# A change to a kernel

A Trainium2 kernel in Tile for eight cores. Each change is traced through the code before it is run; then its result is given, and at the end why.

## The inputs

From the reference program:

~~~python
kernel_name = 'mk_prb_d1_jaxref_r4_a6d52a'
~~~

The reference program's inputs, by name, type and shape, before any split over the cores:

~~~text
L0_attn_x: bfloat16 [1, 4096, 256]
L0_attn_Wq: bfloat16 [256, 256]
L0_attn_bq: bfloat16 [256]
L0_attn_Wk: bfloat16 [256, 256]
L0_attn_bk: bfloat16 [256]
L0_attn_Wv: bfloat16 [256, 256]
L0_attn_bv: bfloat16 [256]
L0_attn_Wo: bfloat16 [256, 256]
L0_attn_bo: bfloat16 [256]
L0_attn_gamma: bfloat16 [256]
L0_attn_beta: bfloat16 [256]
L0_attn_W1: bfloat16 [256, 1024]
L0_attn_b1: bfloat16 [1024]
L0_attn_W2: bfloat16 [1024, 256]
L0_attn_b2: bfloat16 [256]
L0_ffn_gate_w: bfloat16 [8, 256]
L0_ffn_gate_b: bfloat16 [8]
L0_ffn_up_w: bfloat16 [8, 816, 256]
L0_ffn_up_b: bfloat16 [8, 816]
L0_ffn_gp_w: bfloat16 [8, 816, 256]
L0_ffn_gp_b: bfloat16 [8, 816]
L0_ffn_down_w: bfloat16 [8, 256, 816]
L0_ffn_down_b: bfloat16 [8, 256]
~~~

## The kernel

This version passes the check below. Lines that stand in the diff are not repeated here, as marked.

~~~python
import concourse.bass as bass
from concourse import mybir
from concourse.dve_ops import TENSOR_MUL_SAT
FP = mybir.dt.float32
BF = mybir.dt.bfloat16
I32 = mybir.dt.int32
I16 = mybir.dt.int16
U32 = mybir.dt.uint32
ACT = mybir.ActivationFunctionType
ALU = mybir.AluOpType
AX = mybir.AxisListType
ENG = mybir.EngineType
NEG = -1e30
BIG = 3.0e38
def input_shard_spec():
    return {}
def kernel(tc, ins, outs):
    nc = tc.nc
    x = ins["L0_attn_x"][0]
    out = outs[0][0]
    D, T, E, F, FF = 256, 512, 8, 816, 1024
    scale = 32.0 ** -0.5
    why = "the core index is in range(8)"
# ... lines 24 to 34 stand in the diff
        lstart = nc.s_assert_within(pid_s * T - (pid_s > 0) * 64, 0, 4032, skip_runtime_bounds_check_because=why)
        rstart = nc.s_assert_within(pid_s * T + T - (pid_s > 6) * 64, 0, 4032, skip_runtime_bounds_check_because=why)
        nc.sync.dma_start(out=own[:], in_=x[bass.ds(pid_s * T, T), :].rearrange("(t p) d -> p t d", p=128))
# ... lines 38 to 168 stand in the diff
            for c0, c1 in ((0, 512), (512, 640)):
# ... lines 170 to 199 stand in the diff
        top = cp.tile([128, 4, 8], FP, name="top")
# ... lines 201 to 221 stand in the diff
        L = cp.tile([128, 2, 4, E], FP, name="L")
        i8 = iota8[:].broadcast_to([128, 4, E])
        for r in range(2):
            ir = idf[:, :, r:r + 1].broadcast_to([128, 4, E])
            nc.vector.tensor_tensor(out=M[:, r], in0=i8, in1=ir, op=ALU.is_equal)
            nc.vector.tensor_tensor(out=L[:, r], in0=i8, in1=ir, op=ALU.is_gt)
# ... lines 228 to 240 stand in the diff
        cnt = cp.tile([128, 2, E], I32, name="cnt")
        nc.vector.tensor_scalar(cnt[:, 0, :], p2[:, 0:E], 1.0, None, ALU.max)
        nc.vector.tensor_copy(cnt[:, 1, :], p2[:, E:2 * E])
        pos = cp.tile([128, 4, E], FP, name="pos")
        posl = cp.tile([128, 4, E], FP, name="posl")
        nc.vector.tensor_copy(pos[:], pos_ps)
        nc.vector.tensor_tensor(out=posl[:], in0=pos[:], in1=sel[:, 0], op=ALU.mult)
# ... lines 248 to 263 stand in the diff
                if et == ENG.PE:
                    eng.move_shape([eng.shape_register(8 + e)], [[(0, n)]])
                if et == ENG.Activation:
                    eng.move_shape([eng.shape_register(8 + e)], [[(1, n), (512, 7)]])
        def pe(ap, e):
            return ap.shape_from_register(nc.tensor.shape_register(e))
        def ac(ap, e):
            return ap.shape_from_register(nc.scalar.shape_register(e))
# ... lines 272 to 405 stand in the diff
            for c in range(4):
# ... lines 407 to 429 stand in the diff
~~~

## The check

Each version is built for the chip and then run in the instruction-level simulator with its race detector on. The run must end, and the outputs must be finite and agree with the reference within bounds. A version can fail by a data race, a semaphore race, a deadlock, NaN or inf, wrong values, a read of memory that it has not written, or a refusal by the build. The simulator fills memory that was never written with NaN and refuses most reads of bytes that still belong to an earlier tile. Tile gives a tile its slot at its first write; tiles of one tag take their slots in the order in which the code first writes them, while other ready work may be reordered; a deadlock over slots is found when the kernel is built.

## Change 1, to the kernel above

~~~diff
--- before.py
+++ after.py
@@ -24,11 +24,18 @@
     with tc.sbuf_pool(name="const", bufs=1) as cp, \
          tc.sbuf_pool(name="work", bufs=2) as wp, \
          tc.psum_pool(name="psS", bufs=2) as psS, \
+         tc.psum_pool(name="psA", bufs=2) as psA, \
          tc.psum_pool(name="psM", bufs=4) as psM:
-        def ps():
-            return psM.tile([128, 512], FP, name="mm", tag="mm")
-        def psb():
-            return psM.tile([128, 1024], BF, name="mmb", tag="mm")
+        def ps(pool=psM):
+            return pool.tile([128, 512], FP, name="mm", tag="mm")
+        def psb(pool=psM):
+            return pool.tile([128, 1024], BF, name="mmb", tag="mm")
+        ident = cp.tile([128, 128], BF, name="ident")
+        nc.gpsimd.memset(ident[:], 0.0)
+        nc.gpsimd.affine_select(out=ident[:], in_=ident[:], compare_op=ALU.not_equal, fill=1.0,
+                                base=0, pattern=[[-1, 128]], channel_multiplier=1)
+        mhalf = cp.tile([128, 8], FP, name="mhalf")
+        nc.gpsimd.memset(mhalf[:], -0.5)
         pid_s = nc.sync.partition_id()
         own = cp.tile([128, 4, D], BF, name="x_own")
         halo = cp.tile([128, D], BF, name="x_halo")
@@ -38,131 +45,130 @@
         nc.sync.dma_start(out=halo[0:64, :], in_=x[bass.ds(lstart, 64), :])
         nc.sync.dma_start(out=halo[64:128, :], in_=x[bass.ds(rstart, 64), :])
         W = {}
-        for n in ("Wk", "Wq", "Wv", "Wo"):
+        def load_w(n):
             W[n] = cp.tile([128, 2, D], BF, name=n)
             nc.sync.dma_start(out=W[n][:], in_=ins["L0_attn_" + n][:, :].rearrange("(k p) n -> p k n", p=128))
-        wq, wk, wv, wo = W["Wq"], W["Wk"], W["Wv"], W["Wo"]
+        for n in ("Wk", "Wq", "Wv"):
+            load_w(n)
         w1 = cp.tile([128, 2, FF], BF, name="w1")
         w2 = cp.tile([128, 8, D], BF, name="w2")
-        RQ, RK, RV, RG, RB, R1, RD, RGW, RGP = 0, 2, 4, 6, 8, 10, 18, 34, 50
-        brow = cp.tile([128, 128], BF, name="brow")
-        nc.gpsimd.memset(brow[:], 0.0)
-        def row(eng, at, n, src):
-            eng.dma_start(out=brow[at:at + n, :], in_=src)
         two = "(a b) -> a b"
-        row(nc.scalar, RQ, 2, ins["L0_attn_bq"][:].rearrange(two, b=128))
-        row(nc.scalar, RK, 2, ins["L0_attn_bk"][:].rearrange(two, b=128))
-        row(nc.scalar, RGW, 16, ins["L0_ffn_gate_w"][:, :].rearrange("e (k b) -> (e k) b", b=128))
-        row(nc.scalar, RV, 2, ins["L0_attn_bv"][:].rearrange(two, b=128))
-        row(nc.gpsimd, RG, 2, ins["L0_attn_gamma"][:].rearrange(two, b=128))
-        row(nc.gpsimd, RB, 2, ins["L0_attn_beta"][:].rearrange(two, b=128))
-        row(nc.gpsimd, R1, 8, ins["L0_attn_b1"][:].rearrange(two, b=128))
-        row(nc.gpsimd, RD, 16, ins["L0_ffn_down_b"][:, :].rearrange("e (k b) -> (e k) b", b=128))
-        gpb, upb = ins["L0_ffn_gp_b"], ins["L0_ffn_up_b"]
-        row(nc.gpsimd, RGP, 48, gpb[:, 0:768].rearrange("e (m b) -> e m b", b=128))
-        row(nc.gpsimd, RGP + 48, 8, gpb[:, 688:816])
-        ubr = cp.tile([128, F], BF, name="ubr")
-        nc.gpsimd.memset(ubr[:], 0.0)
-        nc.gpsimd.dma_start(out=ubr[0:E, :], in_=upb[:, :])
-        bc = cp.tile([128, 4, D], BF, name="bc")
-        for i, n in enumerate(("gamma", "beta", "b2", "bo")):
-            nc.gpsimd.dma_start(out=bc[:, i, :], in_=ins["L0_attn_" + n][None, :].broadcast_to([128, D]))
+        RQ, RK, RV, RGW, NA = 0, 2, 4, 6, 22
+        rowa = cp.tile([NA, 128], BF, name="rowa")
+        for at, n, src in ((RGW, 16, ins["L0_ffn_gate_w"][:, :].rearrange("e (k b) -> (e k) b", b=128)),
+                           (RK, 2, ins["L0_attn_bk"][:].rearrange(two, b=128)),
+                           (RQ, 2, ins["L0_attn_bq"][:].rearrange(two, b=128)),
+                           (RV, 2, ins["L0_attn_bv"][:].rearrange(two, b=128))):
+            nc.scalar.dma_start(out=rowa[at:at + n, :], in_=src)
         gbb = cp.tile([128, 1, E], BF, name="gbb")
         nc.scalar.dma_start(out=gbb[:, 0, :], in_=ins["L0_ffn_gate_b"][None, :].broadcast_to([128, E]))
         gT, uT, dT = [], [], []
+        dL = cp.tile([128, E, D], BF, name="dL")
         for e in range(E):
             g = cp.tile([128, 2, F], BF, name=f"gT{e}")
             u = cp.tile([128, 2, F], BF, name=f"uT{e}")
-            d = cp.tile([128, 7, D], BF, name=f"dT{e}")
+            d = cp.tile([128, 6, D], BF, name=f"dT{e}")
             nc.sync.dma_start_transpose(out=g[:], in_=ins["L0_ffn_gp_w"][e])
             nc.sync.dma_start_transpose(out=u[:], in_=ins["L0_ffn_up_w"][e])
-            nc.sync.dma_start_transpose(out=d[:, 0:6, :], in_=ins["L0_ffn_down_w"][e][:, 0:768])
-            nc.sync.dma_start_transpose(out=d[:, 6:7, :], in_=ins["L0_ffn_down_w"][e][:, 688:816])
-            nc.gpsimd.memset(d[0:80, 6, :], 0.0)
+            if e == 0:
+                load_w("Wo")
+                nc.sync.dma_start_transpose(out=dL[:].rearrange("p e d -> p (e d)").rearrange("p (o n) -> p o n", o=1),
+                                            in_=ins["L0_ffn_down_w"][:, :, 688:816].rearrange("e d f -> (e d) f"))
+            nc.sync.dma_start_transpose(out=d[:], in_=ins["L0_ffn_down_w"][e][:, 0:768])
             gT.append(g); uT.append(u); dT.append(d)
-            if e == 0:
+            if e == 1:
                 nc.sync.dma_start(out=w1[:], in_=ins["L0_attn_W1"][:, :].rearrange("(k p) n -> p k n", p=128))
                 nc.sync.dma_start(out=w2[:], in_=ins["L0_attn_W2"][:, :].rearrange("(k p) n -> p k n", p=128))
-        ident = cp.tile([128, 128], BF, name="ident")
-        nc.gpsimd.memset(ident[:], 0.0)
-        nc.gpsimd.affine_select(out=ident[:], in_=ident[:], compare_op=ALU.not_equal, fill=1.0,
-                                base=0, pattern=[[-1, 128]], channel_multiplier=1)
+        wq, wk, wv, wo = W["Wq"], W["Wk"], W["Wv"], W["Wo"]
+        def down_w(e, m, k):
+            return dT[e][:, m, k * 128:(k + 1) * 128] if m < 6 else dL[:, e, k * 128:(k + 1) * 128]
         ones = cp.tile([128, 128], BF, name="ones")
-        nc.gpsimd.memset(ones[:], 1.0)
+        nc.vector.memset(ones[:], 1.0)
         zero = cp.tile([128, 128], BF, name="zero")
-        nc.gpsimd.memset(zero[:], 0.0)
-        mhalf = cp.tile([128, 8], FP, name="mhalf")
-        nc.gpsimd.memset(mhalf[:], -0.5)
+        nc.vector.memset(zero[:], 0.0)
         tri = cp.tile([128, 128], BF, name="tri")
-        nc.gpsimd.memset(tri[:], 1.0)
-        nc.gpsimd.affine_select(out=tri[:], in_=tri[:], compare_op=ALU.is_ge, fill=0.0,
-                                base=0, pattern=[[1, 128]], channel_multiplier=-1)
+        nc.vector.memset(tri[:], 1.0)
         masks = cp.tile([128, 3, 256], BF, name="masks")
-        nc.gpsimd.memset(masks[:], 0.0)
+        nc.vector.memset(masks[:], 0.0)
+        tab = cp.tile([128, 9, 64], BF, name="tab")
+        nc.vector.memset(tab[:], 0.0)
+        nc.vector.memset(tab[:, 0, :], NEG)
+        nc.vector.memset(tab[:, 8, :], NEG)
+        last = cp.tile([128, 1], FP, name="last")
+        nc.vector.memset(last[:], 1.0)
+        nc.vector.memset(last[0:80, :], 0.0)
+        pid_v = nc.gpsimd.partition_id()
         for i in range(3):
             nc.gpsimd.affine_select(out=masks[:, i, :], in_=masks[:, i, :], compare_op=ALU.is_ge, fill=NEG,
                                     base=0, pattern=[[1, 256]], channel_multiplier=-1)
             nc.gpsimd.affine_select(out=masks[:, i, :], in_=masks[:, i, :], compare_op=ALU.is_ge, fill=NEG,
                                     base=128, pattern=[[-1, 256]], channel_multiplier=1)
-        tab = cp.tile([128, 9, 64], BF, name="tab")
-        nc.gpsimd.memset(tab[:], 0.0)
-        nc.gpsimd.memset(tab[:, 0, :], NEG)
-        nc.gpsimd.memset(tab[:, 8, :], NEG)
-        pid_v = nc.gpsimd.partition_id()
-        nc.gpsimd.tensor_tensor(out=masks[:, 0, 0:64], in0=masks[:, 0, 0:64],
-                                in1=tab[:, bass.ds(pid_v, 1), :], op=ALU.add)
-        nc.gpsimd.tensor_tensor(out=masks[:, 2, 192:256], in0=masks[:, 2, 192:256],
-                                in1=tab[:, bass.ds(pid_v + 1, 1), :], op=ALU.add)
-        iota = cp.tile([128, 1024], I16, name="iota")
-        nc.gpsimd.iota(iota[:], pattern=[[1, 1024]], base=0, channel_multiplier=0)
-        iota8 = cp.tile([128, 1, E], FP, name="iota8")
-        nc.gpsimd.iota(iota8[:], pattern=[[0, 1], [1, E]], base=0, channel_multiplier=0, allow_small_or_imprecise_dtypes=True)
-        iotap = cp.tile([128, 1], FP, name="iotap")
-        nc.gpsimd.iota(iotap[:], pattern=[[0, 1]], base=0, channel_multiplier=1, allow_small_or_imprecise_dtypes=True)
-        yT = []
-        for e in range(3):
-            yT.append(cp.tile([128, 2, 512], BF, name=f"yT{e}"))
-            nc.gpsimd.memset(yT[e][:], 0.0)
-        yT = [yT[e % 3] for e in range(E)]
+            if i == 0:
+                nc.gpsimd.tensor_tensor(out=masks[:, 0, 0:64], in0=masks[:, 0, 0:64],
+                                        in1=tab[:, bass.ds(pid_v, 1), :], op=ALU.add)
         def ln_stats(src, n, nm):
             st = wp.tile([128, n, 6], FP, name="st" + nm)
             mv = wp.tile([128, n, 2], FP, name="mv" + nm)
             for i in range(n):
                 nc.vector.bn_stats(out=st[:, i, :], in_=src(i))
+            for i in range(n):
                 nc.vector.bn_aggr(out=mv[:, i, :], in_=st[:, i, :])
             rs = wp.tile([128, n], FP, name="rs" + nm)
             nc.gpsimd.tensor_scalar(rs[:], mv[:, :, 1], 1e-5, None, ALU.add)
             nc.gpsimd.tensor_tensor(out=rs[:], in0=rs[:], in1=mhalf[:, 0:n], op=ALU.pow)
             return mv, rs
-        mv, rs = ln_stats(lambda i: own[:, i, :] if i < 4 else halo[:], 5, "1")
+        with tc.high_priority():
+            mv, rs = ln_stats(lambda i: own[:, i, :] if i < 4 else halo[:], 5, "1")
         xn = cp.tile([128, 5, D], BF, name="xn")
         for i in (4, 0, 1, 2, 3):
             src = own[:, i, :] if i < 4 else halo[:]
             nc.vector.tensor_scalar(xn[:, i, :], src, mv[:, i, 0:1], rs[:, i:i + 1], ALU.subtract, ALU.mult)
+        nc.gpsimd.tensor_tensor(out=masks[:, 2, 192:256], in0=masks[:, 2, 192:256],
+                                in1=tab[:, bass.ds(pid_v + 1, 1), :], op=ALU.add)
+        nc.gpsimd.affine_select(out=tri[:], in_=tri[:], compare_op=ALU.is_ge, fill=0.0,
+                                base=0, pattern=[[1, 128]], channel_multiplier=-1)
+        iota8 = cp.tile([128, 1, E], FP, name="iota8")
+        nc.gpsimd.iota(iota8[:], pattern=[[0, 1], [1, E]], base=0, channel_multiplier=0, allow_small_or_imprecise_dtypes=True)
+        iotap = cp.tile([128, 1], FP, name="iotap")
+        nc.gpsimd.iota(iotap[:], pattern=[[0, 1]], base=0, channel_multiplier=1, allow_small_or_imprecise_dtypes=True)
+        iota = cp.tile([128, 1024], I16, name="iota")
+        nc.gpsimd.iota(iota[:], pattern=[[1, 1024]], base=0, channel_multiplier=0)
         xT = cp.tile([128, 2, 512], BF, name="xT")
         for k in range(2):
-            p = psb()
+            p = psb(psA)
             for t in range(4):
                 nc.tensor.transpose(p[:, t * 128:(t + 1) * 128], own[:, t, k * 128:(k + 1) * 128], ident[:])
             nc.scalar.copy(xT[:, k, :], p[:, 0:512])
+        cola = cp.tile([128, NA], FP, name="cola")
+        colab = cp.tile([128, NA], BF, name="colab")
+        p = psb(psA)
+        nc.tensor.transpose(p[:, 0:NA], rowa[:], ident[0:NA, 0:NA])
+        nc.vector.tensor_copy(cola[:], p[:, 0:NA])
+        nc.vector.tensor_copy(colab[:], p[:, 0:NA])
+        qb = cp.tile([128, 2], FP, name="qb")
+        nc.vector.tensor_scalar(qb[:], cola[:, RQ:RQ + 2], scale, None, ALU.mult)
+        gwT = colab[:, RGW:RGW + 16].rearrange("p (e k) -> p k e", k=2)
+        pgate = ps(psA)
+        for t in range(4):
+            for k in range(2):
+                nc.tensor.matmul(pgate[:, t * E:(t + 1) * E], xT[:, k, t * 128:(t + 1) * 128], gwT[:, k, :],
+                                 start=k == 0, stop=k == 1)
+        for k in range(2):
+            nc.tensor.matmul(pgate[:, 32:40], ones[:], gwT[:, k, :], start=k == 0, stop=k == 1)
         xnT = cp.tile([128, 2, 640], BF, name="xnT")
         for k in range(2):
             p = psb()
+            for t in range(4):
+                nc.tensor.transpose(p[:, t * 128:(t + 1) * 128], xn[:, t, k * 128:(k + 1) * 128], ident[:])
             nc.tensor.transpose(p[:, 512:640], xn[:, 4, k * 128:(k + 1) * 128], ident[:])
-            for t in range(4):
-                nc.tensor.transpose(p[:, t * 128:(t + 1) * 128], xn[:, t, k * 128:(k + 1) * 128], ident[:])
-            nc.vector.tensor_copy(xnT[:, k, 64:576], p[:, 0:512])
-            nc.vector.tensor_copy(xnT[:, k, 0:64], p[:, 512:576])
-            nc.vector.tensor_copy(xnT[:, k, 576:640], p[:, 576:640])
-        bcol = cp.tile([128, 128], FP, name="bcol")
-        bcolb = cp.tile([128, 128], BF, name="bcolb")
-        p = psb()
-        nc.tensor.transpose(p[:, 0:128], brow[:], ident[:])
-        nc.vector.tensor_copy(bcol[:], p[:, 0:128])
-        nc.vector.tensor_copy(bcolb[:], p[:, 0:128])
-        def col(r):
-            return bcol[:, r:r + 1]
-        gwT = bcolb[:, RGW:RGW + 16].rearrange("p (e k) -> p k e", k=2)
+            if k == 0:
+                nc.vector.tensor_copy(xnT[:, k, 64:576], p[:, 0:512])
+                nc.vector.tensor_copy(xnT[:, k, 0:64], p[:, 512:576])
+                nc.vector.tensor_copy(xnT[:, k, 576:640], p[:, 576:640])
+            else:
+                nc.scalar.copy(xnT[:, k, 64:576], p[:, 0:512])
+                nc.scalar.copy(xnT[:, k, 0:64], p[:, 512:576])
+                nc.scalar.copy(xnT[:, k, 576:640], p[:, 576:640])
         qT = cp.tile([128, 2, 512], BF, name="qT")
         kT = cp.tile([128, 2, 640], BF, name="kT")
         for m in range(2):
@@ -170,30 +176,23 @@
                 p = ps()
                 for k in range(2):
                     nc.tensor.matmul(p[:, 0:c1 - c0], wk[:, k, m * 128:(m + 1) * 128], xnT[:, k, c0:c1], start=k == 0, stop=k == 1)
-                nc.scalar.activation(kT[:, m, c0:c1], p[:, 0:c1 - c0], ACT.Identity, bias=col(RK + m))
+                nc.scalar.activation(kT[:, m, c0:c1], p[:, 0:c1 - c0], ACT.Identity, bias=cola[:, RK + m:RK + m + 1])
             p = ps()
             for k in range(2):
                 nc.tensor.matmul(p[:], wq[:, k, m * 128:(m + 1) * 128], xnT[:, k, 64:576], start=k == 0, stop=k == 1)
-            nc.scalar.activation(qT[:, m, :], p[:], ACT.Identity, bias=col(RQ + m))
+            nc.scalar.activation(qT[:, m, :], p[:], ACT.Identity, bias=qb[:, m:m + 1], scale=scale)
         v = cp.tile([128, 5, 8, 33], BF, name="v")
-        nc.gpsimd.memset(v[:, :, :, 32:33], 1.0)
+        nc.vector.memset(v[:, :, :, 32:33], 1.0)
         for j in range(5):
             p = ps()
             for k in range(2):
                 nc.tensor.matmul(p[:, 0:D], xnT[:, k, j * 128:(j + 1) * 128], wv[:, k, :], start=k == 0, stop=k == 1)
-            nc.vector.tensor_copy(v[:, j, :, 0:32], p[:, 0:D].rearrange("p (h d) -> p h d", h=8))
+            nc.scalar.copy(v[:, j, :, 0:32], p[:, 0:D].rearrange("p (h d) -> p h d", h=8))
         lg = cp.tile([128, 4, E], FP, name="lg")
-        p = ps()
-        for t in range(4):
-            for k in range(2):
-                nc.tensor.matmul(p[:, t * E:(t + 1) * E], xT[:, k, t * 128:(t + 1) * 128], gwT[:, k, :],
-                                 start=k == 0, stop=k == 1)
-        for k in range(2):
-            nc.tensor.matmul(p[:, 32:40], ones[:], gwT[:, k, :], start=k == 0, stop=k == 1)
         G = cp.tile([128, 1, E], FP, name="G")
-        nc.vector.tensor_copy(G[:, 0, :], p[:, 32:40])
+        nc.vector.tensor_copy(G[:, 0, :], pgate[:, 32:40])
         nc.vector.tensor_tensor(out=lg[:], in0=G[:].broadcast_to([128, 4, E]), in1=mv[:, 0:4, 0:1].broadcast_to([128, 4, E]), op=ALU.mult)
-        nc.vector.tensor_tensor(out=lg[:], in0=p[:, 0:32].rearrange("p (t e) -> p t e", t=4), in1=lg[:], op=ALU.subtract)
+        nc.vector.tensor_tensor(out=lg[:], in0=pgate[:, 0:32].rearrange("p (t e) -> p t e", t=4), in1=lg[:], op=ALU.subtract)
         rs3 = rs[:].rearrange("p (t o) -> p t o", o=1)[:, 0:4, :]
         nc.vector.tensor_tensor(out=lg[:], in0=lg[:], in1=rs3.broadcast_to([128, 4, E]), op=ALU.mult)
         nc.vector.tensor_tensor(out=lg[:], in0=lg[:], in1=gbb[:].broadcast_to([128, 4, E]), op=ALU.add)
@@ -201,21 +200,8 @@
         idx = cp.tile([128, 4, 8], U32, name="idx")
         for t in range(4):
             nc.vector.max(out=top[:, t, :], in_=lg[:, t, :])
+        for t in range(4):
             nc.vector.max_index(idx[:, t, :], top[:, t, :], lg[:, t, :])
-        ex = cp.tile([128, 4, E], FP, name="ex")
-        nc.vector.tensor_tensor(out=ex[:], in0=top[:], in1=top[:, :, 0:1].broadcast_to([128, 4, E]), op=ALU.subtract)
-        nc.scalar.activation(ex[:], ex[:], ACT.Exp)
-        Z = cp.tile([128, 4], FP, name="Z")
-        nc.vector.tensor_reduce(out=Z[:], in_=ex[:], axis=AX.X, op=ALU.add)
-        nc.vector.scalar_tensor_tensor(Z[:], Z[:], 1e-20, ex[:, :, 0], ALU.mult, ALU.add)
-        nc.vector.tensor_tensor(out=Z[:], in0=Z[:], in1=ex[:, :, 1], op=ALU.add)
-        nc.vector.reciprocal(Z[:], Z[:])
-        meta = cp.tile([128, 2, 4, 3], BF, name="meta")
-        for r in range(2):
-            for t in range(4):
-                nc.gpsimd.memset(meta[:, r, t, 0:1], 128.0 * t)
-            nc.gpsimd.tensor_copy(meta[:, r, :, 1], iotap[:].broadcast_to([128, 4]))
-            nc.vector.tensor_tensor(out=meta[:, r, :, 2], in0=ex[:, :, r], in1=Z[:], op=ALU.mult)
         idf = cp.tile([128, 4, 2], FP, name="idf")
         nc.vector.tensor_copy(idf[:], idx[:, :, 0:2])
         M = cp.tile([128, 2, 4, E], FP, name="M")
@@ -228,13 +214,13 @@
         sel = cp.tile([128, 2, 4, E], BF, name="sel")
         nc.vector.tensor_tensor(out=sel[:, 0], in0=M[:, 0], in1=M[:, 1], op=ALU.add)
         nc.vector.tensor_tensor(out=sel[:, 1], in0=L[:, 0], in1=L[:, 1], op=ALU.add)
-        p = ps()
+        p = ps(psA)
         pos_ps = p[:, 0:32].rearrange("p (t e) -> p t e", t=4)
         nc.tensor.matmul(p[:, 0:32], tri[:], sel[:, 0].rearrange("p t e -> p (t e)"), start=True, stop=False, skip_group_check=True)
         for s in range(1, 4):
             nc.tensor.matmul(p[:, s * E:32], ones[:], sel[:, 0, 0:4 - s].rearrange("p t e -> p (t e)"),
                              start=False, stop=s == 3, skip_group_check=True)
-        p2 = ps()
+        p2 = ps(psA)
         for r in range(2):
             for t in range(4):
                 nc.tensor.matmul(p2[:, r * E:(r + 1) * E], ones[:], sel[:, r, t, :], start=t == 0, stop=t == 3)
@@ -248,16 +234,40 @@
         nc.vector.tensor_scalar(posl[:], posl[:], -1.0, None, ALU.add)
         offb = p2[:, E:2 * E].rearrange("p (o e) -> p o e", o=1).broadcast_to([128, 4, E])
         nc.vector.tensor_tensor(out=pos[:], in0=offb, in1=pos[:], op=ALU.add)
-        gp = cp.tile([128, 2, 4], FP, name="gp")
-        for r in range(2):
-            nc.vector.tensor_tensor(out=M[:, r], in0=M[:, r], in1=pos[:], op=ALU.mult)
-            nc.vector.tensor_reduce(out=gp[:, r], in_=M[:, r], axis=AX.X, op=ALU.add)
-        nc.vector.tensor_scalar(gp[:], gp[:], -1.0, None, ALU.add)
+        RG, RB, R1, RD, RGP, NB = 0, 2, 4, 12, 28, 84
+        rowb = cp.tile([NB, 128], BF, name="rowb")
+        gpb, upb = ins["L0_ffn_gp_b"], ins["L0_ffn_up_b"]
+        for at, n, src in ((RGP, 48, gpb[:, 0:768].rearrange("e (m b) -> e m b", b=128)),
+                           (RGP + 48, 8, gpb[:, 688:816]),
+                           (RD, 16, ins["L0_ffn_down_b"][:, :].rearrange("e (k b) -> (e k) b", b=128)),
+                           (R1, 8, ins["L0_attn_b1"][:].rearrange(two, b=128)),
+                           (RG, 2, ins["L0_attn_gamma"][:].rearrange(two, b=128)),
+                           (RB, 2, ins["L0_attn_beta"][:].rearrange(two, b=128))):
+            nc.gpsimd.dma_start(out=rowb[at:at + n, :], in_=src)
+        ubr = cp.tile([128, F], BF, name="ubr")
+        nc.vector.memset(ubr[:], 0.0)
+        nc.gpsimd.dma_start(out=ubr[0:E, :], in_=upb[:, :])
+        bc = cp.tile([128, 4, D], BF, name="bc")
+        for i, n in ((3, "bo"), (1, "beta"), (2, "b2"), (0, "gamma")):
+            nc.gpsimd.dma_start(out=bc[:, i, :], in_=ins["L0_attn_" + n][None, :].broadcast_to([128, D]))
+        yT = []
+        for e in range(2):
+            yT.append(cp.tile([128, 2, 512], BF, name=f"yT{e}"))
+            nc.vector.memset(yT[e][:], 0.0)
+        yT = [yT[e % 2] for e in range(E)]
+        colb = cp.tile([128, NB], FP, name="colb")
+        p = psb(psA)
+        nc.tensor.transpose(p[:, 0:NB], rowb[:], ident[0:NB, 0:NB])
+        nc.vector.tensor_copy(colb[:], p[:, 0:NB])
+        nc.vector.memset(colb[0:80, RGP + 48:RGP + 56], 0.0)
+        def col(r):
+            return colb[:, r:r + 1]
         hints = "an expert gets at most one slot per token"
-        offs = [nc.values_load(cnt[0:1, 1, e:e + 1], engines=[ENG.Pool], min_val=0, max_val=1024,
-                               skip_runtime_bounds_check_because=hints) for e in range(E)]
-        for eng, et in ((nc.tensor, ENG.PE), (nc.scalar, ENG.Activation), (nc.vector, ENG.DVE)):
-            for e in range(E):
+        offs = {}
+        def extents(e):
+            offs[e] = nc.values_load(cnt[0:1, 1, e:e + 1], engines=[ENG.Pool], min_val=0, max_val=1024,
+                                     skip_runtime_bounds_check_because=hints)
+            for eng, et in ((nc.tensor, ENG.PE), (nc.scalar, ENG.Activation), (nc.vector, ENG.DVE)):
                 n = nc.values_load(cnt[0:1, 0, e:e + 1], engines=[et], min_val=1, max_val=512,
                                    skip_runtime_bounds_check_because=hints)
                 eng.move_shape([eng.shape_register(e)], [[(1, n)]])
@@ -272,134 +282,201 @@
         def dv(ap, e):
             return ap.shape_from_register(nc.vector.shape_register(e))
         bow = cp.tile([128, D], FP, name="bow")
-        p = ps()
-        for k in range(2):
-            nc.tensor.matmul(p[:, 0:D], bcolb[:, RV + k:RV + k + 1].broadcast_to([128, 128]), wo[:, k, :], start=k == 0, stop=k == 1)
-        nc.vector.tensor_tensor(out=bow[:], in0=p[:, 0:D], in1=bc[:, 3, :], op=ALU.add)
-        nc.gpsimd.tensor_tensor(out=bc[:, 2, :], in0=bc[:, 2, :], in1=bc[:, 1, :], op=ALU.add)
         res = cp.tile([128, 4, D], FP, name="res")
         xres = cp.tile([128, 4, D], FP, name="xres")
-        for t in range(4):
-            nc.gpsimd.tensor_tensor(out=res[:, t, :], in0=xn[:, t, :], in1=bow[:], op=ALU.add)
-            nc.gpsimd.tensor_tensor(out=xres[:, t, :], in0=own[:, t, :], in1=bc[:, 2, :], op=ALU.add)
-        x1pre = cp.tile([128, 4, D], FP, name="x1pre")
+        def residuals():
+            p = ps(psA)
+            for k in range(2):
+                nc.tensor.matmul(p[:, 0:D], colab[:, RV + k:RV + k + 1].broadcast_to([128, 128]), wo[:, k, :], start=k == 0, stop=k == 1)
+            nc.vector.tensor_tensor(out=bow[:], in0=p[:, 0:D], in1=bc[:, 3, :], op=ALU.add)
+            nc.gpsimd.tensor_tensor(out=bc[:, 2, :], in0=bc[:, 2, :], in1=bc[:, 1, :], op=ALU.add)
+            for t in range(4):
+                nc.gpsimd.tensor_tensor(out=res[:, t, :], in0=xn[:, t, :], in1=bow[:], op=ALU.add)
+            for t in range(4):
+                nc.gpsimd.tensor_tensor(out=xres[:, t, :], in0=own[:, t, :], in1=bc[:, 2, :], op=ALU.add)
         z = cp.tile([128, 4, D], BF, name="z")
-        for t in range(4):
+        P, PT, oo = {}, {}, {}
+        def scores(t, bp):
             mi = 0 if t == 0 else (2 if t == 3 else 1)
-            P = wp.tile([128, 8, 256], BF, name="P")
-            mx = wp.tile([128, 2, 4], FP, name="mx")
-            for bp in range(2):
-                S = psS.tile([128, 2, 512], FP, name="S")
+            if bp == 0:
+                P[t] = wp.tile([128, 8, 256], BF, name="P")
+            mx = wp.tile([128, 2, 2], FP, name="mx")
+            S = []
+            for b in range(2):
+                S.append(psS.tile([128, 2, 256], FP, name="S"))
+                nc.tensor.matmul(S[b][:], ident[:], masks[:, mi:mi + 1, :].broadcast_to([128, 2, 256]), start=True, stop=False,
+                                 skip_group_check=True)
+            for o in range(2):
                 for b in range(2):
-                    nc.tensor.matmul(S[:, b, :], ident[:], masks[:, mi:mi + 1, :].broadcast_to([128, 2, 256]), start=True, stop=False,
+                    r = 32 * (2 * bp + b)
+                    nc.tensor.matmul(S[b][:, o, :], qT[r:r + 32, o, t * 128:(t + 1) * 128],
+                                     kT[r:r + 32, o, t * 128:t * 128 + 256], start=False, stop=True,
                                      skip_group_check=True)
+            for b in range(2):
+                nc.vector.tensor_reduce(out=mx[:, b, :], in_=S[b][:], axis=AX.X, op=ALU.max, negate=True)
                 for o in range(2):
-                    for b in range(2):
-                        r = 32 * (2 * bp + b)
-                        nc.tensor.matmul(S[:, b, o * 256:(o + 1) * 256], qT[r:r + 32, o, t * 128:(t + 1) * 128],
-                                         kT[r:r + 32, o, t * 128:t * 128 + 256], start=False, stop=True,
-                                         skip_group_check=True)
-                nc.vector.tensor_reduce(out=mx[:, bp, :], in_=S[:].rearrange("p b (o n) -> p (b o) n", o=2), axis=AX.X, op=ALU.max)
-                nc.vector.tensor_scalar(mx[:, bp, :], mx[:, bp, :], -scale, None, ALU.mult)
-                for b in range(2):
-                    for o in range(2):
-                        nc.scalar.activation(P[:, o * 4 + 2 * bp + b, :], S[:, b, o * 256:(o + 1) * 256], ACT.Exp,
-                                             bias=mx[:, bp, b * 2 + o:b * 2 + o + 1], scale=scale)
-            PT = wp.tile([128, 2, 8, 128], BF, name="PT")
+                    nc.scalar.activation(P[t][:, o * 4 + 2 * bp + b, :], S[b][:, o, :], ACT.Exp, bias=mx[:, b, o:o + 1])
+        def flip(t):
+            PT[t] = wp.tile([128, 2, 8, 128], BF, name="PT")
             for kt in range(2):
-                p = psb()
+                p = psb(psA)
                 for h in range(8):
-                    nc.tensor.transpose(p[:, h * 128:(h + 1) * 128], P[:, h, kt * 128:(kt + 1) * 128], ident[:])
-                nc.vector.tensor_copy(PT[:, kt, :, :], p[:].rearrange("p (h q) -> p h q", h=8))
-            O = ps()
+                    nc.tensor.transpose(p[:, h * 128:(h + 1) * 128], P[t][:, h, kt * 128:(kt + 1) * 128], ident[:])
+                nc.vector.tensor_copy(PT[t][:, kt, :, :], p[:].rearrange("p (h q) -> p h q", h=8))
+        def pv(t):
+            O = ps(psA)
             for h in range(8):
                 for kt in range(2):
-                    nc.tensor.matmul(O[:, h * 33:(h + 1) * 33], PT[:, kt, h, :], v[:, t + kt, h, :],
+                    nc.tensor.matmul(O[:, h * 33:(h + 1) * 33], PT[t][:, kt, h, :], v[:, t + kt, h, :],
                                      start=kt == 0, stop=kt == 1)
             Ov = O[:, 0:264].rearrange("p (h d) -> p h d", h=8)
             rc = wp.tile([128, 8, 1], FP, name="rc")
             nc.vector.reciprocal(rc[:], Ov[:, :, 32:33])
-            o = wp.tile([128, 8, 32], BF, name="o")
-            nc.vector.tensor_tensor(out=o[:], in0=Ov[:, :, 0:32], in1=rc[:].broadcast_to([128, 8, 32]), op=ALU.mult)
+            oo[t] = wp.tile([128, 8, 32], BF, name="o")
+            nc.vector.tensor_tensor(out=oo[t][:], in0=Ov[:, :, 0:32], in1=rc[:].broadcast_to([128, 8, 32]), op=ALU.mult)
+        def proj(t):
             oT = wp.tile([128, 2, 128], BF, name="oT")
-            p = psb()
-            of = o[:].rearrange("p h d -> p (h d)")
+            p = psb(psA)
+            of = oo[t][:].rearrange("p h d -> p (h d)")
             for k in range(2):
                 nc.tensor.transpose(p[:, k * 128:(k + 1) * 128], of[:, k * 128:(k + 1) * 128], ident[:])
             nc.vector.tensor_copy(oT[:], p[:, 0:256].rearrange("p (k q) -> p k q", k=2))
-            p = ps()
+            p = ps(psA)
             for k in range(2):
                 nc.tensor.matmul(p[:, 0:D], oT[:, k, :], wo[:, k, :], start=k == 0, stop=k == 1)
-            nc.vector.tensor_tensor(out=x1pre[:, t, :], in0=p[:, 0:D], in1=res[:, t, :], op=ALU.add)
-            mv2, rs2 = ln_stats(lambda i: x1pre[:, t, :], 1, "2")
-            nc.vector.tensor_scalar(z[:, t, :], x1pre[:, t, :], mv2[:, 0, 0:1], rs2[:, 0:1], ALU.subtract, ALU.mult)
+            x1pre = wp.tile([128, D], FP, name="x1pre")
+            nc.vector.tensor_tensor(out=x1pre[:], in0=p[:, 0:D], in1=res[:, t, :], op=ALU.add)
+            mv2, rs2 = ln_stats(lambda i: x1pre[:], 1, "2")
+            nc.vector.tensor_scalar(z[:, t, :], x1pre[:], mv2[:, 0, 0:1], rs2[:, 0:1], ALU.subtract, ALU.mult)
             x1 = wp.tile([128, D], FP, name="x1")
             nc.gpsimd.tensor_tensor(out=x1[:], in0=z[:, t, :], in1=bc[:, 0, :], op=ALU.mult)
             nc.gpsimd.tensor_tensor(out=xres[:, t, :], in0=x1[:], in1=xres[:, t, :], op=ALU.add)
         x1T = cp.tile([128, 2, 512], BF, name="x1T", tag="xT")
-        for k in range(2):
-            p = psb()
+        hT = cp.tile([128, 8, 512], BF, name="hT")
+        def ffn_in(k):
+            p = psb(psA)
             for t in range(4):
                 nc.tensor.transpose(p[:, t * 128:(t + 1) * 128], z[:, t, k * 128:(k + 1) * 128], ident[:])
             nc.vector.tensor_scalar(x1T[:, k, :], p[:, 0:512], col(RG + k), col(RB + k), ALU.mult, ALU.add)
-        hT = cp.tile([128, 8, 512], BF, name="hT")
-        for m in range(8):
-            p = ps()
+        def ffn_up(m):
+            p = psS.tile([128, 512], FP, name="S")
             for k in range(2):
                 nc.tensor.matmul(p[:], w1[:, k, m * 128:(m + 1) * 128], x1T[:, k, :], start=k == 0, stop=k == 1)
             nc.scalar.activation(hT[:, m, :], p[:], ACT.Gelu, bias=col(R1 + m))
-        for t in range(4):
-            p = ps()
+        def ffn_down(t):
+            p = ps(psA)
             for k in range(8):
                 nc.tensor.matmul(p[:, 0:D], hT[:, k, t * 128:(t + 1) * 128], w2[:, k, :], start=k == 0, stop=k == 7)
             nc.vector.tensor_tensor(out=xres[:, t, :], in0=p[:, 0:D], in1=xres[:, t, :], op=ALU.add)
         Yp = cp.tile([128, 2, 1536], BF, name="Yp")
-        for e in range(E):
+        xg, hh = {}, {}
+        def gather(e):
+            extents(e)
             Pe = wp.tile([128, 4, 512], BF, name="Pe")
             for t in range(4):
                 nc.vector.tensor_scalar(dv(Pe[:, t, :], e), dv(iota[:, 0:512], e), posl[:, t, e:e + 1], None, ALU.is_equal)
-            xg = wp.tile([128, 2, 512], BF, name="xg")
+            xg[e] = wp.tile([128, 2, 512], BF, name="xg")
             for k in range(2):
                 p = ps()
                 for t in range(4):
                     nc.tensor.matmul(pe(p[:], e), xn[:, t, k * 128:(k + 1) * 128], pe(Pe[:, t, :], e), start=t == 0, stop=t == 3)
-                nc.scalar.activation(ac(xg[:, k, :], e), ac(p[:], e), ACT.Copy)
-            hh = wp.tile([128, 7, 512], BF, name="hh")
-            for m in range(7):
-                c0 = m * 128 if m < 6 else 688
-                pg, pu = ps(), ps()
-                for k in range(2):
-                    nc.tensor.matmul(pe(pg[:], e), gT[e][:, k, c0:c0 + 128], pe(xg[:, k, :], e), start=k == 0, stop=k == 1)
-                gs = wp.tile([128, 512], BF, name="gs", bufs=3)
-                r = RGP + (e * 6 + m if m < 6 else 48 + e)
-                nc.scalar.activation(ac(gs[:], e), ac(pg[:], e), ACT.Identity, bias=col(r))
-                nc.tensor.matmul(pe(pu[:], e), ubr[:, c0:c0 + 128], pe(ident[:, e:e + 1].broadcast_to([128, 512]), 8 + e) if False else
-                                 ident[:, e:e + 1].broadcast_to([128, 512]).shape_from_register(nc.tensor.shape_register(8 + e)), start=True, stop=False)
-                for k in range(2):
-                    nc.tensor.matmul(pe(pu[:], e), uT[e][:, k, c0:c0 + 128], pe(xg[:, k, :], e), start=False, stop=k == 1)
-                nc.vector.custom_op(TENSOR_MUL_SAT, out=dv(hh[:, m, :], e), in0=dv(pu[:], e), in1=dv(gs[:], e), s0=BIG, s1=-BIG)
-            nc.scalar.activation(ac(hh[:], 8 + e), ac(hh[:], 8 + e), ACT.Silu)
+                nc.scalar.activation(ac(xg[e][:, k, :], e), ac(p[:], e), ACT.Copy)
+            hh[e] = wp.tile([128, 7, 512], BF, name="hh")
+        def glu(e, m):
+            c0 = m * 128 if m < 6 else 688
+            pg, pu = ps(), ps()
+            for k in range(2):
+                nc.tensor.matmul(pe(pg[:], e), gT[e][:, k, c0:c0 + 128], pe(xg[e][:, k, :], e), start=k == 0, stop=k == 1)
+            gs = wp.tile([128, 512], BF, name="gs", bufs=3)
+            if m < 6:
+                nc.scalar.activation(ac(gs[:], e), ac(pg[:], e), ACT.Identity, bias=col(RGP + e * 6 + m))
+            else:
+                nc.scalar.activation(ac(gs[:], e), ac(pg[:], e), ACT.Identity, bias=col(RGP + 48 + e), scale=last[:])
+            nc.tensor.matmul(pe(pu[:], e), ubr[:, c0:c0 + 128],
+                             ident[:, e:e + 1].broadcast_to([128, 512]).shape_from_register(nc.tensor.shape_register(8 + e)),
+                             start=True, stop=False)
+            for k in range(2):
+                nc.tensor.matmul(pe(pu[:], e), uT[e][:, k, c0:c0 + 128], pe(xg[e][:, k, :], e), start=False, stop=k == 1)
+            nc.vector.custom_op(TENSOR_MUL_SAT, out=dv(hh[e][:, m, :], e), in0=dv(pu[:], e), in1=dv(gs[:], e), s0=BIG, s1=-BIG)
+        def silu(e):
+            nc.scalar.activation(ac(hh[e][:], 8 + e), ac(hh[e][:], 8 + e), ACT.Silu)
+        def down(e):
             for k in range(2):
                 p = ps()
                 for m in range(7):
-                    nc.tensor.matmul(pe(p[:], e), dT[e][:, m, k * 128:(k + 1) * 128], pe(hh[:, m, :], e), start=m == 0, stop=m == 6)
+                    nc.tensor.matmul(pe(p[:], e), down_w(e, m, k), pe(hh[e][:, m, :], e), start=m == 0, stop=m == 6)
                 nc.vector.tensor_scalar(dv(yT[e][:, k, :], e), dv(p[:], e), col(RD + 2 * e + k), None, ALU.add)
             nc.gpsimd.tensor_copy(Yp[:, :, bass.ds(offs[e], 512)], yT[e][:])
-        pm = ps()
-        nc.tensor.matmul(pm[:, 0:32], zero[:], ident[:, 0:32], start=True, stop=False, skip_group_check=True)
-        for r in range(2):
-            for t in range(4):
-                P2 = wp.tile([128, 1024], BF, name="P2", tag="Pe")
-                nc.vector.tensor_scalar(P2[:], iota[:], gp[:, r, t:t + 1], None, ALU.is_equal)
-                for c in range(8):
-                    nc.tensor.matmul(pm[:, c * 4:c * 4 + 3], P2[:, c * 128:(c + 1) * 128], meta[:, r, t, :],
-                                     start=False, stop=(r, t) == (1, 3), skip_group_check=True)
+        meta = cp.tile([128, 2, 4, 3], BF, name="meta")
+        gp = cp.tile([128, 2, 4], FP, name="gp")
         ms = cp.tile([128, 8, 4], FP, name="ms")
-        nc.vector.tensor_copy(ms[:, :, 0:3], pm[:, 0:32].rearrange("p (c f) -> p c f", c=8)[:, :, 0:3])
-        nc.vector.tensor_tensor(out=ms[:, :, 3], in0=ms[:, :, 0], in1=ms[:, :, 1], op=ALU.add)
-        C = cp.tile([128, 8, 512], BF, name="C", tag="hT")
-        for c in range(8):
-            nc.vector.tensor_scalar(C[:, c, :], iota[:, 0:512], ms[:, c, 3:4], ms[:, c, 2:3], ALU.is_equal, ALU.mult)
+        C = []
+        def weights():
+            ex = cp.tile([128, 4, E], FP, name="ex")
+            nc.vector.tensor_tensor(out=ex[:], in0=top[:], in1=top[:, :, 0:1].broadcast_to([128, 4, E]), op=ALU.subtract)
+            nc.scalar.activation(ex[:], ex[:], ACT.Exp)
+            Z = cp.tile([128, 4], FP, name="Z")
+            nc.vector.tensor_reduce(out=Z[:], in_=ex[:], axis=AX.X, op=ALU.add)
+            nc.vector.scalar_tensor_tensor(Z[:], Z[:], 1e-20, ex[:, :, 0], ALU.mult, ALU.add)
+            nc.vector.tensor_tensor(out=Z[:], in0=Z[:], in1=ex[:, :, 1], op=ALU.add)
+            nc.vector.reciprocal(Z[:], Z[:])
+            for t in range(4):
+                nc.vector.memset(meta[:, :, t, 0:1], 128.0 * t)
+            for r in range(2):
+                nc.vector.tensor_copy(meta[:, r, :, 1], iotap[:].broadcast_to([128, 4]))
+                nc.vector.tensor_tensor(out=meta[:, r, :, 2], in0=ex[:, :, r], in1=Z[:], op=ALU.mult)
+            for r in range(2):
+                nc.vector.tensor_tensor(out=M[:, r], in0=M[:, r], in1=pos[:], op=ALU.mult)
+                nc.vector.tensor_reduce(out=gp[:, r], in_=M[:, r], axis=AX.X, op=ALU.add)
+            nc.vector.tensor_scalar(gp[:], gp[:], -1.0, None, ALU.add)
+        pm = {}
+        def slots(i):
+            if i == 0:
+                pm[0] = ps(psA)
+                nc.tensor.matmul(pm[0][:, 0:32], zero[:], ident[:, 0:32], start=True, stop=False, skip_group_check=True)
+            r, t = i // 4, i % 4
+            P2 = wp.tile([128, 1024], BF, name="P2", tag="Pe")
+            nc.vector.tensor_scalar(P2[:], iota[:], gp[:, r, t:t + 1], None, ALU.is_equal)
+            for c in range(8):
+                nc.tensor.matmul(pm[0][:, c * 4:c * 4 + 3], P2[:, c * 128:(c + 1) * 128], meta[:, r, t, :],
+                                 start=False, stop=i == 7, skip_group_check=True)
+            if i == 7:
+                nc.vector.tensor_copy(ms[:, :, 0:3], pm[0][:, 0:32].rearrange("p (c f) -> p c f", c=8)[:, :, 0:3])
+                nc.vector.tensor_tensor(out=ms[:, :, 3], in0=ms[:, :, 0], in1=ms[:, :, 1], op=ALU.add)
+        def spread(c):
+            if c % 4 == 0:
+                C.append(wp.tile([128, 4, 512], BF, name="C", tag="P"))
+            nc.vector.tensor_scalar(C[c // 4][:, c % 4, :], iota[:, 0:512], ms[:, c, 3:4], ms[:, c, 2:3], ALU.is_equal, ALU.mult)
+        def seq(*steps):
+            return list(steps)
+        def merge(a, b):
+            na, nb = len(a), len(b)
+            i = j = 0
+            while i < na or j < nb:
+                if j >= nb or (i < na and i * nb <= j * na):
+                    a[i](); i += 1
+                else:
+                    b[j](); j += 1
+        def expert_in(e):
+            return [lambda: gather(e)] + [lambda m=m: glu(e, m) for m in range(7)]
+        with tc.manual_schedule(engines={ENG.PE, ENG.Activation, ENG.DVE}):
+            scores(0, 0)
+            scores(0, 1)
+            residuals()
+            merge([lambda: scores(1, 0), lambda: flip(0), lambda: scores(1, 1), lambda: pv(0), lambda: proj(0),
+                   lambda: scores(2, 0), lambda: flip(1), lambda: weights(), lambda: pv(1), lambda: proj(1)],
+                  expert_in(0) + expert_in(1))
+            merge([lambda: scores(2, 1), lambda: flip(2), lambda: pv(2), lambda: proj(2)],
+                  [lambda: silu(0), lambda: silu(1), lambda: gather(2), lambda: down(0), lambda: glu(2, 0), lambda: glu(2, 1), lambda: down(1)])
+            merge([lambda: scores(3, 0), lambda: scores(3, 1), lambda: flip(3), lambda: pv(3), lambda: proj(3)],
+                  [lambda m=m: glu(2, m) for m in range(2, 7)] + expert_in(3))
+            merge([lambda: silu(2), lambda: silu(3)] + expert_in(4) + [lambda: down(2), lambda: down(3)],
+                  [lambda k=k: ffn_in(k) for k in range(2)] + [lambda m=m: ffn_up(m) for m in range(8)])
+            merge([lambda: silu(4)] + expert_in(5) + [lambda: down(4), lambda: silu(5)],
+                  [lambda t=t: ffn_down(t) for t in range(4)] + [lambda i=i: slots(i) for i in range(8)])
+            merge(expert_in(6) + [lambda: down(5), lambda: silu(6)] + expert_in(7) + [lambda: down(6), lambda: silu(7)],
+                  [lambda c=c: spread(c) for c in range(8)])
+            down(7)
         yn = [cp.tile([128, 4, D], BF, name="yna", tag="qT"), cp.tile([128, 4, D], BF, name="ynb", tag="z")]
         for h in range(2):
             p = psb()
@@ -407,23 +484,23 @@
                 for k in range(2):
                     nc.tensor.transpose(p[:, (c * 2 + k) * 128:(c * 2 + k + 1) * 128],
                                         Yp[:, k, (h * 4 + c) * 128:(h * 4 + c + 1) * 128], ident[:])
-            pv = p[:].rearrange("p (c d) -> p c d", c=4)
+            pvw = p[:].rearrange("p (c d) -> p c d", c=4)
             if h == 0:
-                nc.vector.tensor_copy(yn[0][:], pv)
+                nc.vector.tensor_copy(yn[0][:], pvw)
             else:
-                nc.scalar.copy(yn[1][:], pv)
+                nc.scalar.copy(yn[1][:], pvw)
         fin = cp.tile([128, 4, D], BF, name="fin")
         for t in range(4):
             p = ps()
             for c in range(8):
-                nc.tensor.matmul(p[:, 0:D], C[:, c, t * 128:(t + 1) * 128], yn[c // 4][:, c % 4, :], start=c == 0, stop=c == 7)
+                nc.tensor.matmul(p[:, 0:D], C[c // 4][:, c % 4, t * 128:(t + 1) * 128], yn[c // 4][:, c % 4, :], start=c == 0, stop=c == 7)
             nc.vector.tensor_tensor(out=fin[:, t, :], in0=p[:, 0:D], in1=xres[:, t, :], op=ALU.add)
-        every = [cp.tile([128, 8, D], BF, name=f"every{t}", tag=g) for t, g in enumerate(("w1", "w2", "res", "x1pre"))]
-        with tc.collective(replica_groups=[list(range(8))], shared_outs=[v[:] for v in every], sems=1) as cc:
-            (recv,) = cc.sems
-            for t in range(4):
-                cc.remote_dma_broadcast_einops(every[t][:], fin[:, t, :], remote_sem=recv, repeat="R p f -> S p R f")
-            cc.wait_inc(recv, 64, acquire=[v[:] for v in every])
+        every = [wp.tile([128, 8, D], BF, name=f"every{t}", tag="PT") for t in range(2)] + \
+                [cp.tile([128, 8, D], BF, name=f"every{t}", tag=g) for t, g in ((2, "w1"), (3, "w2"))]
         ov = out[:, :].rearrange("(r t p) d -> t p r d", t=4, p=128)
-        for t in range(4):
-            nc.sync.dma_start(out=ov[t], in_=every[t][:])
+        with tc.collective(replica_groups=[list(range(8))], shared_outs=[a[:] for a in every], sems=4) as cc:
+            for t in range(4):
+                cc.remote_dma_broadcast_einops(every[t][:], fin[:, t, :], remote_sem=cc.sems[t], repeat="R p f -> S p R f")
+            for t in range(4):
+                cc.wait_inc(cc.sems[t], 16, acquire=[every[t][:]])
+                nc.sync.dma_start(out=ov[t], in_=every[t][:])
~~~

### Trace

1. Hunks in order.
 - Pools: psA (2) added beside psS (2) and psM (4); `ident` and `mhalf` move up.
 - Loads: `brow` becomes `rowa` [22,128] and later `rowb` [84,128]; the last down chunk moves to `dL`; `dT` shrinks to 6 chunks.
 - Masks and tables: memsets move to Vector; `last` is new; `yT` drops from 3 to 2.
 - Front: `cola`, `colab`, `qb`; gate matmuls move up into `pgate` on psA; the score scale folds into `qT`.
 - Routing: weights and `gp` move into `weights()`; `colb` replaces `bcol`.
 - Body: everything becomes functions (`scores`, `flip`, `pv`, `proj`, `gather`, `glu`, `silu`, `down`, `slots`, `spread`), interleaved by `merge` under `tc.manual_schedule` for PE, Activation and DVE.
 - Tags: `C` goes to tag "P", `x1pre` to the work pool, `every` to "PT", "w1", "w2".
 - End: four semaphores, one per broadcast.

2. PSUM banks. Does the added pool fit? `S` was [128,2,512] fp32, two banks, times 2 bufs. It is now [128,2,256] fp32, 2048 bytes, one bank. The sum is 2 + 2 + 4 = 8, which is exactly what the Trainium skill's PSUM page gives per partition.

3. SBUF growth. `dL` adds 4096 and `dT` loses 8 × 512 = 4096. `yT` loses 2048. `x1pre` goes from 4096 to 2 × 1024. The row and column tiles go from 1024 to 988. The total falls by about 4 KiB, so space is no suspicion.

4. Expert tail chunk. Before, `nc.gpsimd.memset(d[0:80, 6, :], 0.0)` dropped the overlap 688..767. Is it now counted twice? For m = 6, `scale=last[:]` has rows 0..79 at 0, and `nc.vector.memset(colb[0:80, RGP + 48:RGP + 56], 0.0)` zeroes the bias. So `gs` is 0 there, the product is 0 and Silu leaves 0. Rows 80..127 keep scale 1. The overlap contributes nothing.

5. Score scale. `qT` is `scale * (Wq x) + qb`, with `qb = scale * bq`. The maximum is negated in the reduce, and Exp uses that bias without a scale. The mask stays -1e30 unscaled, still far below any score. In `S`, the mask matmul with `start=True` covers the whole bank, and later matmuls use `start=False`, adding where bits are set. The values agree.

6. Column transposes. `rowa[:]` is [22,128], the identity slice 22×22, the output `p[:, 0:NA]` has an even count of 22. `rowb` gives 84, also even. The PSUM page's pairing of 2-byte transpose outputs is met. All 22 and all 84 rows are loaded: 2+2+2+16, and 2+2+8+16+56. No unwritten bytes.

7. psA slots. `pgate` is held until the `lg` subtraction. The next users are `p` (positions) and `p2`; `p` is copied to `pos` before `colb`'s tile needs a slot. In the body each user is drained by an op in the same step, except `pm[0]`, which holds one slot over `slots(0)`..`slots(7)`, while `ffn_down` takes the other and drains it on each step. That advances.

8. Tags "P" and "PT", two slots each. P0, P1, then P2 at `scores(2,0)`, which follows `flip(0)`, the last reader of P0. P3 at `scores(3,0)` follows `flip(1)`. C0 and C1 come after `flip(3)`. PT2 is written in `flip(2)`, after `pv(0)`; PT3 after `pv(1)`. These orders hold.

9. Tag "hh", default bufs 2 in `wp`. The first write is the `custom_op` of `glu(e, 0)`; the last readers are `down(e)`'s matmuls. Does each new hh find its slot's earlier owner already finished?
 - hh0 and hh1 are written in the first merge.
 - hh2: the list is `silu(0)`, `silu(1)`, `gather(2)`, `down(0)`, `glu(2,0)`. `down(0)` precedes, so slot 0 is free.
 - hh3: `expert_in(3)` comes a merge later, after `down(1)`. Free.
 - hh4: list a is `[silu(2), silu(3)] + expert_in(4) + [down(2), down(3)]`. `merge` keeps the order inside a, so `glu(4,0)`..`glu(4,6)` come before `down(2)`. At `glu(4,0)` both slots hold hh2 and hh3, neither of them read by its `down`. The write of hh4 needs hh2 released, and the release needs `down(2)`.

10. Can `down(2)` get ahead? Under `tc.manual_schedule(engines={ENG.PE, ENG.Activation, ENG.DVE})`, the PE and DVE order appears meant to be the written one, and `down(2)`'s matmuls stand behind those of `glu(4,*)`. Suppose instead that ready work may pass. `down(2)` takes `p = ps()` from psM, tag "mm", 4 slots. Tiles of a tag are first written in code order, so all 14 `pg`/`pu` tiles of `glu(4,0..6)` come first. `pu` of m = 0 is released only by the `custom_op` that writes `hh[4]`, which is blocked. `pg` of m = 0 frees after its Identity activation. Each further m leaves one `pu` held, and `gs` (3 bufs) also stays held, since the blocked `custom_op`s read it. With four slots the sequence stops at about m = 3, so `down(2)`'s tile cannot be reached. The cycle is hh4 write → hh2 release → `down(2)` → mm slot → `pu`(4,0) release → hh4 write. The other list in this merge, `ffn_in` and `ffn_up`, uses psA and psS and frees neither.

11. Remaining places. hh5 follows `down(3)`, hh6 follows `down(4)`, hh7 follows `down(5)`: consistent. `xg` is read only by `glu`, so `gather(4)` finds xg2 free. `yT` with two buffers has its reader, the copy to `Yp`, inside `down(e)`. The four receive semaphores each get one broadcast set and a wait of 16, instead of one shared wait of 64; no count disagrees.

12. Weighing. Space, banks, tail masking, scaling and the other tags close. The hh order in the fifth merge is a slot cycle that holds both with strict order and with reordering, and it does not depend on data. It should be met when slots are assigned, at the build, before anything is simulated. The forecast is a deadlock over the two hh slots at `glu(4, 0)`.

Verdict before the run: it deadlocks (chance of passing: 4 in 100).

### Result

The version deadlocked.

~~~text
concourse.bass_interp.DeadlockException: Deadlock detected!
Tile every2_2217 (needed by I-2220, InstRemoteDMABroadcastHostgenTriggerAnt from kernel.py::501) is waiting for a slot of tag 'w1' of pool 'const' (bufs=1); all of that tag's slots are held by w1_129.
Tile every3_2218 (needed by I-2220, InstRemoteDMABroadcastHostgenTriggerAnt from kernel.py::501) is waiting for a slot of tag 'w2' of pool 'const' (bufs=1); all of that tag's slots are held by w2_130.
Tile hh_1436 (needed by I-1450, InstCustomDveAnt from kernel.py::400) is waiting for a slot of tag 'hh' (without tag= or offset=, a tile's tag is its name) of pool 'work' (bufs=2); all of that tag's slots are held by hh_1008, hh_1239.
Tile mm_1480 (needed by I-1485, InstMatmult from kernel.py::395) is waiting for a slot of tag 'mm' (without tag= or offset=, a tile's tag is its name) of pool 'psM' (bufs=4); all of that tag's slots are held by mm_1442, mm_1456, mm_1470, mm_1479.
Tile gs_1483 (needed by I-1484, InstActivation from kernel.py::392) is waiting for a slot of tag 'gs' (without tag= or offset=, a tile's tag is its name) of pool 'work' (bufs=3); all of that tag's slots are held by gs_1445, gs_1459, gs_1473.
If the tiles on a line above must be live at the same time, raise bufs= for their tag or give some of them another tag.
Core 0, ins I-1464, InstCustomDveAnt from kernel.py::400 deadlocked waiting for instruction I-1450, InstCustomDveAnt from kernel.py::400 to start in instruction I-1464
Core 0, ins I-1478, InstCustomDveAnt from kernel.py::400 deadlocked waiting for instruction I-1464, InstCustomDveAnt from kernel.py::400 to start in instruction I-1478
Core 0, ins I-1486, InstMatmult from kernel.py::399 deadlocked waiting for instruction I-1485, InstMatmult from kernel.py::395 to start in instruction I-1486
Core 0, ins I-1487, InstMatmult from kernel.py::399 deadlocked waiting for instruction I-1486, InstMatmult from kernel.py::399 to start in instruction I-1487
[cut]
~~~

## Trying a fix

Steps 9 and 10 found it. hh_1436 is hh[4], wanted by I-1450; hh_1008 and hh_1239 are hh[2] and hh[3]. mm_1442, mm_1456 and mm_1470 are blocked `pu` tiles. The fix puts `down(2)` ahead of `glu(4, 0)`. The w1 and w2 lines are consequences; the message is cut.

~~~diff
--- before.py
+++ after.py
@@ -471,5 +471,6 @@
             merge([lambda: scores(3, 0), lambda: scores(3, 1), lambda: flip(3), lambda: pv(3), lambda: proj(3)],
                   [lambda m=m: glu(2, m) for m in range(2, 7)] + expert_in(3))
-            merge([lambda: silu(2), lambda: silu(3)] + expert_in(4) + [lambda: down(2), lambda: down(3)],
+            merge([lambda: silu(2), lambda: silu(3), lambda: gather(4), lambda: down(2)] +
+                  [lambda m=m: glu(4, m) for m in range(7)] + [lambda: down(3)],
                   [lambda k=k: ffn_in(k) for k in range(2)] + [lambda m=m: ffn_up(m) for m in range(8)])
             merge([lambda: silu(4)] + expert_in(5) + [lambda: down(4), lambda: silu(5)],
~~~

`down(2)` now reads hh[2] before `glu(4, 0)` writes hh[4], as the second merge does for experts 0 and 2. `down(3)` still precedes expert 5, and the copies into `Yp` keep expert order. No tile, count or byte is added. The remaining risk is a fault hidden until now by the build's stop: a refusal, a race in the four-semaphore ending, or a wrong value. Nothing printed shows one. Chance of passing: 82 in 100.

The patched version passed the check.

The pass confirms that moving `down(2)` ahead of the `glu(4, m)` calls removes the slot cycle, and that no further fault shows in the check; the patched version was not run on a chip. The patch cures the fault and adds only the order that expert 4 needs. It gives up placing `down(2)` behind expert 4's gate and up matmuls. `down(3)` stays last in its list, before expert 5, so no other place needs mending.

## Why change 1 failed

The rule is a tag's slot count: with two slots, and the `down` calls in expert order as here, the last read of one expert's `hh` must come before the first write of the `hh` two experts later. It comes from the stated check, which gives a tile its slot at its first write and keeps the first writes of one tag in code order. In the passing kernel's loop each expert's down matmuls preceded the next expert's first `hh` write. In the patched list `gather(4)` may stay ahead of `down(2)`, since it only calls `tile()` for `hh` and writes none of it.

On a chip. The build stops while the instructions are being ordered, so no program exists and nothing reaches a chip.

The trace in hindsight. Step 9 decided it by tracking the two `hh` owners merge by merge, and step 10 closed the cycle whether or not ready work may pass. Two details are false, and the verdict rests on neither. Step 12 calls the failing `merge` the fifth, but it is the fourth of six. Step 7 has `ffn_down` take the other psA slot while `pm[0]` is held, but `merge` keeps the order inside its list, so all four `ffn_down` calls come before `slots(0)`; the psA order still advances. Step 10's "appears meant to be the written one" was a guess about `tc.manual_schedule`, and nothing rested on it. The patched version differs from the failing one only in that list and passed, so the doubts closed in steps 2 to 8 and 11 are settled as far as the check goes.

To carry over. When a loop over experts is split into functions and interleaved, list for each multi-buffered tag the first write of tile n + bufs and the last read of tile n, and check that the read comes first in the new order, or that it can be scheduled ahead of the write without a slot or a result that itself waits for that write.
